# A change to a kernel

A Trainium2 kernel in raw Bass. Each change is traced through the code before it is run; then its result is given, and at the end why.

## The inputs

From the reference program:

~~~python
kernel_name = 'mk_gnn_ffn_d2_gnn_r16_4bb171'
~~~

The reference program's inputs, by name, type and shape:

~~~text
x: float32 [6250, 256]
src: int32 [100000]
dst: int32 [100000]
edge_attr_4: float32 [100000, 4]
edge_weight: float32 [100000]
L0_gnn_W1: float32 [256, 512]
L0_gnn_b1: float32 [512]
L0_gnn_W2: float32 [512, 256]
L0_gnn_b2: float32 [256]
L0_ffn_router_w: float32 [8, 256]
L0_ffn_w1: float32 [8, 256, 256]
L0_ffn_b1: float32 [8, 256]
L0_ffn_w2: float32 [8, 256, 256]
L0_ffn_b2: float32 [8, 256]
L1_gnn_mlp_w: float32 [5, 512, 256]
L1_gnn_mlp_b: float32 [5, 256]
L1_gnn_ew1: float32 [5, 1, 128]
L1_gnn_ew2: float32 [5, 3, 128]
L1_gnn_bn_g: float32 [5, 256]
L1_gnn_bn_b: float32 [5, 256]
L1_ffn_W_gat: float32 [256, 16]
L1_ffn_att_src: float32 [4, 4]
L1_ffn_att_dst: float32 [4, 4]
L1_ffn_b_gat: float32 [16]
L1_ffn_ln_gamma: float32 [16]
L1_ffn_ln_beta: float32 [16]
L1_ffn_W1: float32 [4, 256, 512]
L1_ffn_b1: float32 [4, 512]
L1_ffn_W2: float32 [4, 512, 256]
L1_ffn_b2: float32 [4, 256]
L1_ffn_edge_index: int32 [2, 65536]
~~~

## The kernel

This version passes the check below. Parts that the changes do not touch are left out, as marked.

~~~python
from contextlib import ExitStack
import concourse.bass as bass
from concourse import mybir
F32 = mybir.dt.float32
I32 = mybir.dt.int32
BF16 = mybir.dt.bfloat16
F16 = mybir.dt.float16
ALU = mybir.AluOpType
ACT = mybir.ActivationFunctionType
AX = mybir.AxisListType
ds = bass.ds
P = 128
N, D = 6250, 256
NT = -(-N // P)
NP = NT * P
FB = D // P
# ... lines 17 to 32 left out
LAYERS = 5
HEADS, XD = 4, 4
HX = HEADS * XD
# ... lines 36 to 39 left out
START = 1
TW = D + 4
AW = HEADS + HX
TRI = 3 * HEADS
GAW = AW + TRI // 2
# ... lines 45 to 52 left out
RA, RC, RD = 3, 6, 2
HW_N = 16
HCODES = HW_N * P
# ... lines 56 to 59 left out
NQ = LQ + HQ
# ... lines 61 to 75 left out
class Chain:
    def __init__(self, eng, sem, base=0):
        self.eng, self.sem, self.n = eng, sem, base
    def __call__(self, ins, wait=True):
# ... lines 80 to 83 left out
def hold(eng):
    eng.nop(nofuse=True)
class Shared:
    pass
class Space:
    def __init__(self, nc, ctx, sems, name):
        self.nc, self.ctx, self.sems, self.name = nc, ctx, sems, name
    def sb(self, name, shape, dt=F32):
        return self.ctx.enter_context(self.nc.sbuf_tensor(f"{self.name}_{name}", shape, dt))[:]
    def ps(self, name, shape):
        return self.ctx.enter_context(self.nc.psum_tensor(f"{self.name}_{name}", shape, F32))[:]
    def sem(self, name, dma=False, pool_dma=False):
        handle = self.nc.alloc_semaphore(f"{self.name}_{name}")
        if not pool_dma:
            self.sems.append(handle)
        if not (dma or pool_dma):
            self.nc.sync.sem_inc(handle, START)
        return handle
class Sort:
    def __init__(self, sp, sh, T, nchunks, key, rec, row, cw, one, cuts=(), keys=NT, win=None):
        parts, self.one, self.keys = P, one, keys
        self.sh, self.parts, self.T, self.nchunks = sh, parts, T, nchunks
# ... lines 106 to 111 left out
        self.by = self.win
# ... lines 113 to 116 left out
        self.after = sp.sb("after", [keys, nchunks])
# ... lines 118 to 123 left out
        self.link, self.summed, self.turned = sp.sem("link"), sp.sem("summed"), sp.sem("turned")
        self.after_done, self.winsum, self.rows_done = sp.sem("after_done"), sp.sem("winsum"), sp.sem("rows_done")
        self.part_done = sp.sem("part_done")
    def dve(self, nc, dve):
        sh, parts = self.sh, self.parts
        link = Chain(dve, self.link)
# ... lines 130 to 136 left out
        before, keys = link.n, self.keys
# ... lines 138 to 144 left out
        nc.vector.sem_inc(self.counted, 1)
        dve.wait_ge(self.summed, START + 1)
        link = Chain(dve, self.link, before + keys)
# ... lines 148 to 151 left out
        nc.vector.sem_inc(self.ends_done, 1)
# ... lines 153 to 164 left out
        sh = self.sh
# ... lines 166 to 174 left out
    def _place(self, nc, dve, link, t0, t1, more):
        sh, parts, n_t, before = self.sh, self.parts, t1 - t0, link.n
# ... lines 177 to 203 left out
        link = Chain(dve, self.link, before + keys * per)
# ... lines 205 to 213 left out
        nc.vector.sem_inc(self.part_done, 1)
        return link
    def pe(self, nc, pe):
        sh, parts = self.sh, self.parts
# ... lines 218 to 222 left out
        sh = self.sh
# ... lines 224 to 231 left out
class PackedSort(Sort):
    def __init__(self, sp, sh, T, key, rec, row, one, rows, srcs, win):
# ... lines 234 to 236 left out
        self.by, self.srcs = sp.sb("by", [P, T]), srcs
# ... lines 238 to 245 left out
        self.begun = self.after[:, 0:NQ // U]
# ... lines 247 to 249 left out
        self.total, self.before = sp.sb("total", [P, 1]), self.sums[:, 3 * P:3 * P + 1]
        self.at, self.over = sp.sb("at", [P, HW_N]), sp.sb("over", [P, HW_N])
        self.totalled, self.ranked = sp.sem("totalled"), sp.sem("ranked")
    def _mark(self, nc, dve, link):
        sh, row = self.sh, slice(PAIR_ROW, PAIR_ROW + 1)
# ... lines 255 to 279 left out
        nc.vector.sem_inc(self.totalled, 1)
# ... lines 281 to 289 left out
    def _tables(self, nc, dve, link):
        sh, keys, row = self.sh, self.keys, slice(PAIR_ROW, PAIR_ROW + 1)
# ... lines 292 to 311 left out
        nc.vector.sem_inc(self.marked, 1)
# ... lines 313 to 317 left out
        nc.vector.sem_inc(self.after_done, 1)
# ... lines 319 to 324 left out
        nc.vector.sem_inc(self.rows_done, 1)
# ... lines 326 to 328 left out
        nc.vector.sem_inc(self.rows_done, 1)
# ... lines 330 to 340 left out
        nc.tensor.matmul(self.before, self.sh.below, self.total, start=True, stop=True).then_inc(self.ranked, 1)
        super().pe(nc, pe)
    def _tables_pe(self, nc, pe):
        sh, keys = self.sh, self.keys
# ... lines 345 to 349 left out
        for n, by in enumerate((sh.ones[0:keys, :], self.split)):
# ... lines 351 to 357 left out
        nc.tensor.matmul(self.wide[:, 0:NQ // U], self.split, self.begun, start=True, stop=True).then_inc(self.winsum, 1)
class Scatter:
    def __init__(self, sp, T, row, rec, table, last_lanes=P):
        self.T, self.row, self.rec, self.table, self.last_lanes = T, row, rec, table, last_lanes
        self.written = [sp.sem(f"written{h}", pool_dma=True) for h in range(RINGS)]
# ... lines 363 to 387 left out
class Gather:
    def __init__(self, sp, nchunks, nodes, table, width, place=True):
        self.table, self.width = table, width
        self.turns = nchunks // SU
        self.nodes = nodes
        self.rows = [sp.sb(f"rows{s}", [P, U, width]) for s in range(S)] if place else None
        self.here = [sp.sem(f"here{s}", pool_dma=True) for s in range(S)]
        self.used = sp.sem("used")
# ... lines 396 to 405 left out
class Aggregate:
    def __init__(self, sp, sh, g, edges, cw, agg, agge=None, place=True, by=None):
        self.by = by
        self.sh, self.g, self.edges, self.cw, self.agg, self.agge = sh, g, edges, cw, agg, agge
        self.hot = [sp.sb(f"hot{s}", [P, U, P]) for s in range(S)] if place else None
        self.turns = g.turns
        self.hot_ready = sp.sem("hot_ready")
        self.bank = [sp.ps(f"bank{u}", [P, 512]) for u in range(U)]
        self.added = [sp.sem(f"added{u}") for u in range(U)]
        if agge is not None:
            self.edge_added = sp.sem("edge_added")
# ... lines 417 to 441 left out
    def _sums(self, nc, dve, it, i, s, edge_terms):
        for u, w in enumerate(windows_of(nc, mybir.EngineType.DVE, self.cw, i * SU + s * U, U)):
            dve.wait_ge(self.g.used, START + it * SU + (s * U + u + 1 + AHEAD))
            dve.wait_ge(self.added[(u - 1) % U], START + it * S + s + (u > 0))
            to = self.agg[:, :, ds(w * P, P)]
            prod = self.bank[u][:, 0:D].rearrange("p (f n) -> p f n", f=FB)
            nc.vector.tensor_tensor(to, to, prod, ALU.add).then_inc(self.added[u], 1)
# ... lines 449 to 473 left out
class PairAggregate(Aggregate):
    HALVES = 2
    def __init__(self, sp, sh, g, sort_tables, agg, agge, place, weight, listed, by, flat):
        rows = sort_tables[PAIR_ROW:PAIR_ROW + 1, :].bitcast(I32)
        super().__init__(sp, sh, g, None, rows[:, 0:NPR], agg, agge, place=False, by=by)
        self.flat, self.listed = flat, listed
        self.slots, self.land = rows[:, PAIR_SLOT:PAIR_SLOT + NPR], rows[:, PAIR_LAND:PAIR_LAND + NPR // U]
        self.free = rows[:, PAIR_FREE:PAIR_FREE + NQ // U]
        self.place, self.weight = place, weight
        self.near = [sp.sb(f"near{h}", [P, U, TW]) for h in range(self.HALVES)]
        self.attr = [sp.sb(f"attr{h}", [P, U, 4]) for h in range(self.HALVES)]
        self.raw = sp.sb("raw", [P, SU, RC])
        self.raw_here = [sp.sem(f"raw_here{s}", dma=True) for s in range(S)]
        self.landed, self.copied, self.attr_made = sp.sem("landed"), sp.sem("copied"), sp.sem("attr_made")
# ... lines 488 to 490 left out
    def dve(self, nc, dve, l, edge_terms, after_set):
        turns = self.turns_in(l)
        self._matrices(nc, dve, l, 0, 0, edge_terms)
        for i in range(turns):
            for s in range(S):
                if s + 1 < S:
                    self._matrices(nc, dve, l, i, s + 1, edge_terms)
                elif i + 1 < turns:
                    self._matrices(nc, dve, l, i + 1, 0, edge_terms)
                self._sums(nc, dve, pairs_before(l) // SU + i, i, s, edge_terms)
                after_set(i, s)
# ... lines 502 to 519 left out
        it = pairs_before(l) // SU + i
# ... lines 521 to 553 left out
    def sp(self, nc, sp, l, edge_terms):
        turns, turn0 = chunks_in(l) // SU, chunks_before(l) // SU
        def relay(i, s):
# ... lines 557 to 561 left out
            nc.sync.sem_inc(self.landed, 1)
# ... lines 563 to 583 left out
class Blocks:
    RING, LEAD = 3, 32
    def __init__(self, sp, sh, rows, take, table):
        tables = rows[PAIR_ROW:PAIR_ROW + 1, :].bitcast(I32)
        self.sh, self.table = sh, table
        self.windows, self.end = tables[:, LP:NPR], tables[:, PAIR_END:PAIR_END + NT]
        self.source, self.cell = take(P, HP), take(P, HP)
        self.codes = take(P, HCODES // 2).bitcast(F16)
        self.src_hot = [take(P, P // 2).bitcast(BF16) for _ in range(self.RING)]
        self.cell_hot = [take(P, HCODES // 2).bitcast(BF16) for _ in range(self.RING)]
        self.kept = [take(P, HCODES // 2).bitcast(F16) for _ in range(2)]
        self.zero = take(P, 1)
        self.bank = sp.ps("bank", [P, 2 * HCODES])
        self.clear, self.hots, self.paired = sp.sem("clear"), sp.sem("hots"), sp.sem("paired")
        self.taken, self.ready, self.zeroed = sp.sem("taken"), sp.sem("ready"), sp.sem("zeroed")
        self.stored = [sp.sem(f"stored{j}", dma=True) for j in range(2)]
# ... lines 600 to 605 left out
    def dve(self, nc, dve):
        nc.vector.memset(self.zero, 0.0).then_inc(self.zeroed, 1)
        for j in range(2):
            nc.vector.memset(self.half(j), 0.0).then_inc(self.clear, 1)
        for n in range(HW_N):
            ins = nc.vector.tensor_scalar(self.codes[:, n * P:(n + 1) * P], self.sh.iota, float(n * P), None, ALU.add)
        ins.then_inc(self.ready, 1)
        dve.wait_ge(self.ready, START + 1)
        for n in range(HP):
            j = n % self.RING
            if n >= self.RING:
                dve.wait_ge(self.paired, START + n - self.RING + 1)
                hold(dve)
            nc.vector.tensor_scalar(self.src_hot[j], self.codes[:, 0:P], self.source[:, n:n + 1], None, ALU.is_equal)
            nc.vector.tensor_scalar(self.cell_hot[j], self.codes, self.cell[:, n:n + 1], None,
                                    ALU.is_equal).then_inc(self.hots, 1)
# ... lines 622 to 633 left out
    def act(self, nc, act):
        act.wait_ge(self.zeroed, START + 1)
# ... lines 636 to 650 left out
    def sp(self, nc, sp):
        for w in range(NT):
            sp.wait_ge(self.taken, START + w + 1)
            hold(sp)
            sp.dma_start(self.table[w], self.kept[w % 2]).then_inc(self.stored[w % 2], 16)
        for j in range(2):
            sp.wait_ge(self.stored[j], len(range(j, NT, 2)) * 16)
class Dense:
# ... lines 659 to 664 left out
    def __init__(self, sp, sh, rows, table, blocks, banks):
        tables = rows[PAIR_ROW:PAIR_ROW + 1, :].bitcast(I32)
        self.sh, self.table, self.blocks, self.bank = sh, table, blocks, banks
        self.at = tables[:, PAIR_HEAVY:PAIR_HEAVY + HW_N]
        flat = sh.h.rearrange("p f n -> p (f n)")
        words, slot = HW_N * 3 * D // 2, self.SPAN * HCODES // 2
        self.thirds = flat[:, 0:words].bitcast(BF16).rearrange("p (k q d) -> p k q d", k=HW_N, q=3)
        self.slot = [flat[:, words + j * slot:words + (j + 1) * slot].bitcast(F16).rearrange(
            "p (w c) -> p w c", w=self.SPAN) for j in range(2)]
        at = words + 2 * slot - HW_N * D
        self.fresh = flat[:, at:at + HW_N * D].rearrange("p (k d) -> p k d", k=HW_N)
        self.fresh_here = sp.sem("dense_fresh_here", dma=True)
        self.here = [sp.sem(f"dense_here{j}", dma=True) for j in range(2)]
        self.cut, self.split = sp.sem("dense_cut"), sp.sem("dense_split")
        self.summed = sp.sem("dense_summed")
        self.scaled, self.joined = sp.sem("dense_scaled"), sp.sem("dense_joined")
# ... lines 681 to 687 left out
    def load_table(self, nc, act, l):
        for k0 in range(0, HW_N, 4):
            windows = numbers_of(nc, mybir.EngineType.Activation, self.at, k0, 4, NT - 1)
            for k, w in enumerate(windows):
                act.dma_start(self.fresh[:, k0 + k, :],
                              self.table[ds(w * P, P), 0:D]).then_inc(self.fresh_here, 16)
    def load_blocks(self, nc, act, l, g):
        n = self.width(g)
        act.dma_start(self.slot[g % 2][:, 0:n, :],
                      self.blocks[g * self.SPAN:g * self.SPAN + n].rearrange("w p c -> p w c")).then_inc(self.here[g % 2], 16)
# ... lines 698 to 732 left out
    def dve(self, nc, dve, l, i, s, settled):
# ... lines 734 to 747 left out
        for u in units:
# ... lines 749 to 754 left out
            to = self.sh.agg[:, f, at:at + n]
            nc.vector.tensor_tensor(to, to, bank, ALU.add).then_inc(self.joined, 1)
# ... lines 757 to 759 left out
class Grow:
    HB1, HB2, PRES, SLOTS1, SLOTS2, HIDS = 4, 2, 3, 3, 4, 4
    LEAD, COST1, COST2 = 64, 5.0, 1.76
    def __init__(self, sp, sh, spare, room, x0, both, x2, first, router, mixture):
        self.sh, self.tok, self.x0, self.both, self.x2 = sh, sh.agg, x0, both, x2
# ... lines 765 to 767 left out
        weights = sp.sb("weights", [P, FB * self.HB1 * P + self.HB1 * D])
# ... lines 769 to 785 left out
        self.first_here, self.head_here = sp.sem("first_here", dma=True), sp.sem("head_here", dma=True)
        self.x_here = [sp.sem(f"x_here{j}", dma=True) for j in range(2)]
        self.biases_here = sp.sem("biases_here", dma=True)
        self.expert_here = [sp.sem(f"expert_here{e}", dma=True) for e in range(XB)]
        self.both_stored = [sp.sem(f"both_stored{j}", dma=True) for j in range(2)]
        self.base_here = [sp.sem(f"base_here{j}", dma=True) for j in range(3)]
        self.x2_stored = [sp.sem(f"x2_stored{j}", dma=True) for j in range(3)]
# ... lines 793 to 800 left out
        self.link = sp.sem("link")
# ... lines 802 to 804 left out
    def sp(self, nc, sp):
        w1, b1, w2, b2 = self.first
        sp.dma_start(self.v1, w1.rearrange("(f p) h -> p f h", p=P)).then_inc(self.first_here, 16)
        sp.dma_start(self.c1, b1.rearrange("(b p) -> p b", p=P),
                     allow_slow_non_contiguous=True).then_inc(self.first_here, 16)
# ... lines 810 to 813 left out
        for f in range(FB):
            sp.dma_start(self.head[:, f, :], self.router[:, f * P:(f + 1) * P].rearrange("e p -> p e"),
                         allow_slow_non_contiguous=True).then_inc(self.head_here, 16)
        w1, b1, w2, b2 = self.mixture
        sp.dma_start(self.b1, b1.rearrange("e (b p) -> p (e b)", p=P),
                     allow_slow_non_contiguous=True).then_inc(self.biases_here, 16)
# ... lines 820 to 848 left out
        sh = self.sh
# ... lines 850 to 1111 left out
class LastFfn:
    def __init__(self, sp, sh, tok, HB, w1, b1, w2, b2, share, base, out, parts, take):
        self.tok, self.HB, self.d, self.share, self.base, self.out = tok, HB, (w1, b1, w2, b2), share, base, out
        self.parts = parts
        tiles = [take(P, GT, D) for _ in range(7)] + [sp.sb("tile", [P, GT, D])]
        self.acc, self.old = tiles[0:2], [tiles[2 + 2 * n:4 + 2 * n] for n in range(len(parts))]
        self.w1, self.w2 = sp.sb("w1", [P, FB, HB * P]), sp.sb("w2", [P, HB, D])
        self.b1, self.b2 = sp.sb("b1", [P, HB]), sp.sb("b2", [P, D])
        self.hid = [sp.sb(f"hid{j}", [P, HB, GW]) for j in range(2)]
        self.pre = [sp.ps(f"pre{j}", [P, 2, 512]) for j in range(2)]
        self.y = [sp.ps(f"y{j}", [P, 512]) for j in range(4)]
        self.loaded = sp.sem("loaded", dma=True)
        self.here, self.stored = ([sp.sem(f"{n}{j}", dma=True) for j in range(2)] for n in ("here", "stored"))
        self.pre_done, self.act_done, self.y_done = sp.sem("pre_done"), sp.sem("act_done"), sp.sem("y_done")
        self.y_used, self.part_added, self.link = sp.sem("y_used"), sp.sem("part_added"), sp.sem("link")
    def sp_load(self, nc, sp):
        w1, b1, w2, b2 = self.d
        sp.dma_start(self.w1, w1.rearrange("(f p) h -> p f h", p=P)).then_inc(self.loaded, 16)
        sp.dma_start(self.b1, b1.rearrange("(b p) -> p b", p=P), allow_slow_non_contiguous=True).then_inc(self.loaded, 16)
        sp.dma_start(self.w2, w2.rearrange("(b p) d -> p b d", p=P)).then_inc(self.loaded, 16)
        sp.dma_start(self.b2, b2.partition_broadcast(P)).then_inc(self.loaded, 16)
    def sp(self, nc, sp):
        rows = self.out.shape[0] - (NG - 1) * GW
        whole, rest = rows // P, rows % P
        def load(g):
# ... lines 1137 to 1140 left out
            for old, (table, _) in zip(self.old, self.parts):
                sp.dma_start(old[j], group_rows(table, g)).then_inc(self.here[j], 16)
# ... lines 1143 to 1158 left out
    def pe(self, nc, pe):
        HB = self.HB
# ... lines 1161 to 1181 left out
        pe.wait_ge(self.loaded, 4 * 16)
# ... lines 1183 to 1187 left out
    def act(self, nc, act):
        act.wait_ge(self.loaded, 4 * 16)
# ... lines 1190 to 1198 left out
    def dve(self, nc, dve):
        terms = len(self.parts) + 1
        dve.wait_ge(self.loaded, 4 * 16)
# ... lines 1202 to 1220 left out
class Norm:
    def __init__(self, sp, sh, src, normed=None, both=None, tok=None, head=None, head_out=None, add=None,
                 summed=None, depth=2):
        self.sh, self.src, self.normed, self.both, self.tok = sh, src, normed, both, tok
# ... lines 1225 to 1231 left out
        self.here = [sp.sem(f"here{j}", dma=True) for j in range(depth)]
        self.link, self.stored = sp.sem("link"), sp.sem("stored")
# ... lines 1234 to 1254 left out
    def sp(self, nc, sp):
        def load(g, j):
            sp.dma_start(self.x[j % self.depth], group_rows(self.src, g)).then_inc(self.here[j % self.depth], 16)
# ... lines 1258 to 1287 left out
    def dve(self, nc, dve):
        def group(g, j, i, last):
# ... lines 1290 to 1320 left out
            else:
                nc.vector.sem_inc(self.out_done, 1)
# ... lines 1323 to 1379 left out
class Degree:
    COLS = 16
    STEPS = -(-E1T // COLS)
    def __init__(self, sp, sh, win, rec, out):
        self.sh, self.win, self.rec, self.place, self.out = sh, win, rec, rec[:, :, 1], out
        bf = mybir.dt.bfloat16
        self.in_win = [sp.sb(f"in_win{j}", [P, self.COLS, NT], bf) for j in range(2)]
        self.in_place = [sp.sb(f"in_place{j}", [P, self.COLS, P], bf) for j in range(2)]
        self.away_win, self.away = sp.sb("away_win", [P, self.COLS, NT], bf), sp.sb("away", [P, self.COLS, P], bf)
        self.low, self.dinv = sp.sb("low", [NT, P]), sp.sb("dinv", [NT, P])
        bank = sp.ps("bank", [P, 512])
        self.deg, self.col = bank[0:NT, 0:P], bank[:, P:P + NT]
        self.squared, self.made, self.counted = sp.sem("squared"), sp.sem("made"), sp.sem("counted")
        self.floored, self.some_done, self.root_done = sp.sem("floored"), sp.sem("some_done"), sp.sem("root_done")
        self.inverted = sp.sem("inverted")
        self.dinv_done, self.turned = sp.sem("dinv_done"), sp.sem("turned")
        self.stored = sp.sem("stored", dma=True)
# ... lines 1397 to 1399 left out
        sh = self.sh
# ... lines 1401 to 1421 left out
    def act_step(self, nc, act, i):
# ... lines 1423 to 1431 left out
        for to, away in ((self.in_win[j], self.away_win), (self.in_place[j], self.away)):
            ins = nc.scalar.activation(to[:, 0:n, :], away[:, 0:n, :], ACT.Relu, bias=self.sh.ones[:, 0:1], scale=-1.0)
# ... lines 1434 to 1438 left out
        nc.scalar.activation(self.dinv, self.dinv, ACT.Sqrt).then_inc(self.root_done, 1)
    def sp(self, nc, sp):
# ... lines 1441 to 1454 stand in the diff
        self.a = PairAggregate(sp, sh, self.g, *pairs, by=sh.dinv_row, flat=place)
        self.g.rows = [place[:, s * U * TW:(s + 1) * U * TW].rearrange("p (u w) -> p u w", u=U) for s in range(S)]
# ... lines 1457 to 1465 stand in the diff
        self.tab = [tabled[:, k, 0:D] for k in range(2)] + [bank[:, 0:D] for bank in self.a.bank]
        self.ntab = len(self.tab)
        self.edge_banks = [self.own[:, o, 0:HW] for o in range(FB)] + [bank[:, 0:HW] for bank in self.a.bank]
# ... lines 1469 to 1476 stand in the diff
        self.ew_made, self.ew_kept = sp.sem("ew_made"), sp.sem("ew_kept")
        self.own_done, self.own_added = sp.sem("own_done"), sp.sem("own_added")
        self.dense = Dense(sp, sh, rows, table, blocks, [self.own[:, o, :] for o in range(FB)] +
# ... lines 1480 to 1482 left out
        return l * self.TILES
    def own_at(self, l, i, s):
# ... lines 1485 to 1504 stand in the diff
                sp.wait_ge(self.row_done, START + l * NT + t1)
                hold(sp)
                at = t0 % self.RING
                sp.dma_start(self.table[t0 * P:t1 * P, 0:words].rearrange("(t p) d -> p t d", p=P),
                             self.rows[:, at:at + t1 - t0, 0:words]).then_inc(self.stored[n], 16)
            self.a.sp(nc, sp, l, l == 0)
# ... lines 1511 to 1522 stand in the diff
                    ins = nc.scalar.activation(sh.agg[:, f, m * HW:(m + 1) * HW], self.zero.to_broadcast([P, HW]),
                                               ACT.Identity, bias=self.b[:, l * FB + f:l * FB + f + 1])
# ... lines 1525 to 1533 left out
        for l in range(LAYERS):
# ... lines 1535 to 1545 left out
            self.a.act(nc, act, l, l == 0, self.zero, before_set)
# ... lines 1547 to 1558 left out
    def pool(self, nc, pool):
        nc.gpsimd.memset(self.agge, 0.0).then_inc(self.edge_clear, 1)
        at = GROW_D + SPREAD_D + BUILD_D
        self.scat.pool(nc, pool, at, at + FIRST_D)
        at = at + FIRST_D
        for l in range(LAYERS):
# ... lines 1565 to 1568 left out
            if l + 1 < LAYERS:
                self.scat.pool(nc, pool, at, at + PER_D[l])
                at = at + PER_D[l]
    def pe(self, nc, pe):
        sh = self.sh
        nc.tensor.sem_inc(self.g.used, AHEAD)
        nc.tensor.sem_inc(self.a.edge_added, U)
        def nodes(l):
            w = self.w
            pe.wait_ge(self.w_here, (l + 1) * 16)
# ... lines 1579 to 1588 left out
            for f in range(FB):
                ins = nc.tensor.matmul(self.ewp, self.ewt[:, l, f, :], w[:, FB + f, :], start=(f == 0),
                                       stop=(f == FB - 1))
            ins.then_inc(self.ew_made, 1)
        def own(l, m):
            pe.wait_ge(self.own_added, START + self.own_base(l) + m)
            hold(pe)
            for o in range(FB):
# ... lines 1597 to 1600 left out
                if l:
                    ins = nc.tensor.matmul(self.own[:, o, 0:HW], self.ewm[:, o * P:(o + 1) * P],
                                           self.agge[:, ds(m * HW, HW)], start=False, stop=True)
            ins.then_inc(self.own_done, 1)
        def edge(m):
            for o in range(FB):
                n = m * FB + o
                if n >= len(self.edge_banks):
# ... lines 1609 to 1615 stand in the diff
                pe.wait_ge(self.ew_kept, START + l + 1)
            for i in range(self.a.turns_in(l)):
                for s in range(S):
# ... lines 1619 to 1629 left out
                    pe.wait_ge(self.a.added[b], START + NPR // U)
                for m in range(self.TILES):
                    edge(m)
# ... lines 1633 to 1641 stand in the diff
            for t0, t1, n in self.STORES:
                if l or t0 >= self.RING:
                    dve.wait_ge(self.stored[t0 // GT % 2], START + (l * self.STORED[t0 // GT % 2] +
# ... lines 1645 to 1656 left out
            nc.vector.tensor_copy(self.ewm, self.ewp).then_inc(self.ew_kept, 1)
# ... lines 1658 to 1684 left out
        for l in range(LAYERS):
# ... lines 1686 to 1708 left out
            link(nc.vector.tensor_tensor(sh.scale, self.bn_g[:, l * FB:(l + 1) * FB], self.rstd, ALU.mult))
            link(nc.vector.tensor_tensor(self.part, self.mv[:, :, 0], sh.scale, ALU.mult))
            nc.vector.tensor_tensor(sh.shift, self.bn_b[:, l * FB:(l + 1) * FB], self.part,
# ... lines 1712 to 1720 left out
class Shares:
    def __init__(self, sp, v, E, all_first, share, tiles=None):
        self.v, self.E, self.all_first, self.share = v, E, all_first, share
        if tiles is None:
            tiles = [sp.sb(n, [P, NT, E]) for n in ("rank", "cmp", "ex")] + [sp.sb(n, [P, NT]) for n in ("most", "total")]
        self.rank, self.cmp, self.ex, self.most, self.total = tiles
        self.low_done, self.ex_done = sp.sem("gate_low"), sp.sem("gate_ex")
    def dve(self, nc, dve, link):
        E = self.E
        wide = lambda x: x.rearrange("p (t o) -> p t o", o=1).to_broadcast([P, NT, E])
        link(nc.vector.tensor_reduce(self.most, self.v, AX.X, ALU.max))
        nc.vector.tensor_tensor(self.ex, self.v, wide(self.most), ALU.subtract).then_inc(self.low_done, 1)
        dve.wait_ge(self.ex_done, START + 1)
        if self.all_first:
            link(nc.vector.tensor_reduce(self.total, self.ex, AX.X, ALU.add))
            link(nc.vector.reciprocal(self.total, self.total))
            link(nc.vector.tensor_tensor(self.ex, self.ex, wide(self.total), ALU.mult))
        top2(nc, link, self.ex if self.all_first else self.v, self.rank, self.cmp, E)
        link(nc.vector.scalar_tensor_tensor(self.share, self.rank, 1.5, self.ex, ALU.is_lt, ALU.mult))
        link(nc.vector.tensor_reduce(self.total, self.share, AX.X, ALU.add))
        link(nc.vector.tensor_scalar(self.total, self.total, 1e-12, None, ALU.max))
        link(nc.vector.reciprocal(self.total, self.total))
        link(nc.vector.tensor_tensor(self.share, self.share, wide(self.total), ALU.mult))
# ... lines 1744 to 1746 left out
class Tail:
    EARLY, ALL = 2, 3
    HB = 4
# ... lines 1750 to 1758 left out
    def __init__(self, sp, sh, h16, table, edges, cw, share, d, weights, ys, room):
        self.sh, self.h16, self.table, self.edges, self.cw, self.d = sh, h16, table, edges, cw, d
        self.share, self.ys = share, ys
        self.w1, self.w2, self.b1, self.b2 = weights
        self.pairs = NC2 // (2 * V)
# ... lines 1764 to 1802 left out
        self.loaded, self.stored = sp.sem("loaded", dma=True), sp.sem("stored", dma=True)
# ... lines 1804 to 1823 left out
    def sp(self, nc, sp):
        for n, src in enumerate(self.d):
            sp.dma_start(self.att[:, n, :], src.partition_broadcast(P)).then_inc(self.loaded, 16)
        sp.wait_ge(self.rows_ready, START + 1)
        hold(sp)
        sp.dma_start(self.table.rearrange("(t p) w -> p t w", p=P), self.row).then_inc(self.stored, 16)
        for g in range(0, NG):
            for e in range(self.EARLY):
                sp.wait_ge(self.y_kept, START + (self.unit(g, e) + 1) * GT)
                hold(sp)
                sp.dma_start(group_rows(self.ys[e], g), self.keep).then_inc(self.y_stored, 16)
        for g in range(0, NG):
            sp.wait_ge(self.y_kept, START + (self.unit(g, self.EARLY) + 1) * GT)
            hold(sp)
            sp.dma_start(group_rows(self.ys[self.EARLY], g), self.keep).then_inc(self.y_stored, 16)
        sp.wait_ge(self.y_stored, START + NG * self.ALL * 16)
# ... lines 1840 to 1865 left out
        sh = self.sh
# ... lines 1867 to 1932 left out
        sh = self.sh
# ... lines 1934 to 2037 left out
    def _max(self, nc, dve, c, w, red):
        dve.wait_ge(self.reduced, START + c + 2)
        dve.wait_ge(self.maxed, START + c)
        to = self.top[:, ds(w, 1), :]
        nc.vector.tensor_tensor(to, to, red, ALU.max).then_inc(self.maxed, 1)
    def dve(self, nc, dve):
        sh = self.sh
        link = Chain(dve, self.link)
        dve.wait_ge(self.loaded, 5 * 16)
# ... lines 2047 to 2052 left out
        for n, to in ((0, self.row[:, :, 0:HEADS]), (1, self.node[:, :, 0:HEADS])):
# ... lines 2054 to 2076 left out
        nc.vector.sem_inc(self.reduced, 1)
        nc.vector.sem_inc(self.consts, 1)
# ... lines 2079 to 2145 left out
        def add(k, h, last=False):
# ... lines 2147 to 2149 left out
            for u, w in enumerate(windows):
                dve.wait_ge(self.summed, START + k * V + u)
                to = self.sums[:, ds(w, 1), :].rearrange("p o c -> p (o c)")
                nc.vector.tensor_tensor(to, to, self.pd[h][:, u * 32:u * 32 + AW], ALU.add).then_inc(self.summed, 1)
# ... lines 2154 to 2214 left out
class AddTurned:
    def __init__(self, sp, sh, table):
        self.sh, self.table = sh, table
        self.x = [sp.sb(f"x{j}", [P, D]) for j in range(2)]
        self.turn = sp.ps("turn", [P, 512])[:, 0:D]
        self.here = [sp.sem(f"here{j}", dma=True) for j in range(2)]
        self.turned, self.added = sp.sem("turned"), sp.sem("added")
    def sp(self, nc, sp):
        def load(t, j, n):
            sp.wait_ge(self.turned, START + t - 1) if n is None else sp.wait_ge(self.turned, START)
            hold(sp)
            sp.dma_start(self.x[j], self.table[ds(t * P, P), :]).then_inc(self.here[j], 16)
        load(0, 0, 0)
        load(1, 1, 0)
        for i in range(1, NT // 2):
            for j in range(2):
                load(i * 2 + j, j, None)
        load(NT - 1, (NT - 1) % 2, None)
# ... lines 2233 to 2241 left out
    def dve(self, nc, dve, t):
        dve.wait_ge(self.turned, START + t + 1)
        hold(dve)
        to = self.sh.agg[:, :, ds(t * P, P)]
        nc.vector.tensor_tensor(to, to, self.turn.rearrange("p (f n) -> p f n", f=FB), ALU.add).then_inc(self.added, 1)
class Spread:
    FROM = LQ // P
    def __init__(self, sp, sh, take, numbers, srcs, pair_q, pair_w, place, source, cell):
        self.sh, self.numbers, self.pair_q, self.pair_w, self.place = sh, numbers, pair_q, pair_w, place
        self.srcs, self.blocks = srcs[:, self.FROM * P:NQ], (source, cell)
# ... lines 2252 to 2263 left out
        self.made, self.taken, self.link, self.coded = sp.sem("made"), sp.sem("taken"), sp.sem("link"), sp.sem("coded")
# ... lines 2265 to 2292 left out
    def _codes(self, nc, link):
        sh, code, i, j = self.sh, self.code, self.code_i, self.code_j
# ... lines 2295 to 2303 left out
        nc.vector.sem_inc(self.coded, 1)
    def dve(self, nc, dve):
        dve.wait_ge(self.numbered, START + 1)
        link = Chain(dve, self.link)
# ... lines 2308 to 2331 left out
def program(nc, x, src, dst, edge_attr_4, edge_weight, L0_gnn_W1, L0_gnn_b1, L0_gnn_W2, L0_gnn_b2, L0_ffn_router_w,
# ... lines 2333 to 2335 left out
    table = lambda name, shape: nc.dram_tensor(name, shape, F32, kind="Internal").ap()
    x0, xn0, both1, x2, x3 = (table(n, [NP, D]) for n in ("x0", "xn0", "both1", "x2", "x3"))
    listA, listC, listD = (table(n, [P * c, r]) for n, c, r in
                           (("listA", NC1, RA), ("listC", NQ, RC), ("listD", NC2, RD)))
    dinv = table("dinv", [NT, P])
    nodesC, nodesD = table("nodesC", [NP, TW]), table("nodesD", [NP, GAW])
    blocks = nc.dram_tensor("blocks", [NT, P, HCODES], F16, kind="Internal").ap()
    parts_y = [table(f"part_y{e}", [NP, D]) for e in range(Tail.ALL)]
    lanes = lambda lst: lst.rearrange("(p c) w -> p (c w)", p=P)
    with ExitStack() as whole:
        sb = lambda name, shape, dt=F32: whole.enter_context(nc.sbuf_tensor(name, shape, dt))[:]
        sh = Shared()
        rows = sb("rows", [P, NP])
        cwD = rows[64:65, 0:NC2].bitcast(I32)
        sh.agge = rows[0:4, :]
        sh.h, sh.agg = sb("h", [P, FB, NP]), sb("agg", [P, FB, NP])
        sh.ident, sh.iota, sh.ones = (sb(n, [P, P]) for n in ("ident", "iota", "ones"))
        sh.wincol = sb("wincol", [P, 2 * NT])
        sh.src_count, sh.first = sb("src_count", [P, NT]), sb("first", [P, 1])
        sh.scale, sh.shift, sh.dinv_col = sb("scale", [P, FB]), sb("shift", [P, FB]), sb("dinv_col", [P, NT])
# ... lines 2356 to 2376 left out
        sh.chunkrow, sh.below = take(P, max(NC1, NPR)), take(P, P)
# ... lines 2378 to 2391 left out
        def setup(space):
# ... lines 2393 to 2397 left out
            zero = sp_.sb("zero", [NP - N, D])
            src_here, loaded = sp_.sem("src_here", dma=True), sp_.sem("loaded", dma=True)
            stored, listA_here = sp_.sem("stored", dma=True), sp_.sem("listA_here", dma=True)
            const, padded, recs, ready = (sp_.sem(n) for n in ("const", "padded", "recs", "ready"))
            ended = sp_.sem("ended")
            def load(sp, to, of, done):
                whole, rest = of[0:E1W * P], of[E1W * P:E1]
                if len(of.shape) == 1:
                    sp.dma_start(to[:, 0:E1W], whole.rearrange("(p t) -> p t", p=P)).then_inc(done, 16)
                    sp.dma_start(to[0:E1R, E1W:E1T], rest.rearrange("(p t) -> p t", t=1)).then_inc(done, 16)
                else:
                    sp.dma_start(to[:, 0:E1W, :], whole.rearrange("(p t) w -> p t w", p=P)).then_inc(done, 16)
                    sp.dma_start(to[0:E1R, E1W, :], rest).then_inc(done, 16)
            with nc.Block() as block:
                @block.sync
                def _(sp):
# ... lines 2414 to 2419 left out
                    for n, to in ((0, from_sb), (1, to_sb)):
                        sp.dma_start(to, L1_ffn_edge_index[n].rearrange("(p t) -> p t",
                                                                                      p=P)).then_inc(loaded, 16)
# ... lines 2423 to 2428 left out
                    sp.dma_start(x0[N:NP, :], zero).then_inc(stored, 16)
# ... lines 2430 to 2434 left out
                def _(pool):
# ... lines 2436 to 2453 left out
                    nc.gpsimd.memset(zero, 0.0).then_inc(padded, 1)
# ... lines 2455 to 2472 left out
                def _(act):
                    act.wait_ge(loaded, 8 * 16)
# ... lines 2475 to 2491 left out
        def place_first(space):
            norm = Norm(space("norm"), sh, x0, normed=xn0, depth=1)
            with ExitStack() as psum:
                numbers = space("numbers")
                bank, numbers_made = numbers.ps("bank", [P, 512]), numbers.sem("made")
                one = bank[:, 0:1]
                sortC = PackedSort(space("sortC"), sh, E1T, dst_sb, recC, rowC, one, rows, src_sb, winC)
                sortD = Sort(space("sortD"), sh, E2T, NC2, to_sb, recD, rowD, cwD, one)
# ... lines 2500 to 2521 left out
        def first_sums(space):
            sp_ = space("sums")
            edges = sp_.sb("edges", [P, NC1, RA])
            g = Gather(space("gather"), NC1, lambda c: edges.bitcast(I32)[:, c, 0:1], xn0, D)
            a = Aggregate(space("agg"), sh, g, edges, cwA, sh.agg)
            add = AddTurned(space("add"), sh, xn0)
            deg = Degree(space("deg"), sh, winC, recC, dinv)
            here, zeroed = sp_.sem("here", dma=True), sp_.sem("zeroed")
            with nc.Block() as block:
                @block.sync
                def _(sp):
                    sp.dma_start(edges.rearrange("p c w -> p (c w)"), lanes(listA)).then_inc(here, 16)
# ... lines 2534 to 2546 left out
                def _(dve):
                    nc.vector.memset(sh.agg, 0.0).then_inc(zeroed, 1)
                    dve.wait_ge(zeroed, START + 1)
# ... lines 2550 to 2558 left out
                def _(pe):
                    nc.tensor.sem_inc(g.used, AHEAD)
# ... lines 2561 to 2576 left out
        def dense(space, ffn, pool_part=None, ones=None):
# ... lines 2578 to 2600 left out
        def grow_rows(space):
            row = lambda a: a.rearrange("(o m) -> o m", o=1)
            grow = Grow(space("grow"), sh, cut(sh.h, spare_from), rows[:, PAIR_W + NPR:], x0, both1, x2,
# ... lines 2604 to 2606 left out
            with nc.Block() as block:
# ... lines 2608 to 2614 left out
                def _(pool):
                    scatC.pool(nc, pool, 0, E1T, grow.reached)
                    scatC.pool_done(pool)
                    nc.gpsimd.dma_start(listed.rearrange("p c w -> p (c w)"), lanes(listC)).then_inc(listed_here, 16)
# ... lines 2619 to 2626 left out
        def messages(space):
            sp_ = space("msg")
            edges = sp_.sb("edges", [P, NQ], I32)
# ... lines 2630 to 2635 stand in the diff
                listed = take(P, NQ, RC)
                source, cell = take(P, HP), take(P, HP)
                spread = Spread(space2("spread"), sh, take, listed[:, :, 1], listed.bitcast(I32)[:, :, 0],
                                rows[:, PAIR_Q:PAIR_Q + NPR], rows[:, PAIR_W:PAIR_W + NPR], place, source, cell)
                with nc.Block() as block:
# ... lines 2641 to 2646 stand in the diff
                        act.wait_ge(listed_here, 16)
                        hold(act)
                        nc.scalar.copy(edges, listed.bitcast(I32)[:, :, 0])
# ... lines 2650 to 2654 left out
                    @block.tensor
                    def _(pe):
                        pe.wait_ge(listed_here, 16)
# ... lines 2658 to 2663 stand in the diff
            with ExitStack() as part:
                build = Blocks(Space(nc, part, sp_.sems, "msg_blocks"), sh, rows, cut(sh.agg, NQ * RC), blocks)
                with nc.Block() as block:
# ... lines 2667 to 2676 left out
                    def _(pe):
                        build.pe(nc, pe)
                    @block.vector
# ... lines 2680 to 2687 stand in the diff
                    layers.sp(nc, sp)
                @block.scalar
# ... lines 2690 to 2700 left out
        def last_mixture(space):
            sp_ = space("gat")
            share = sp_.sb("share", [P, NT, XD])
            with ExitStack() as part:
                space2 = lambda n: Space(nc, part, sp_.sems, "gat_" + n)
                q = space2("in")
                h16, edges = q.sb("h16", [P, NT, HX]), q.sb("edges", [P, NC2, RD])
# ... lines 2708 to 2710 left out
                here, edges_here, listed = q.sem("here", dma=True), q.sem("edges_here", dma=True), q.sem("listed")
                with ExitStack() as part1:
# ... lines 2713 to 2715 left out
                    with nc.Block() as block:
                        @block.sync
                        def _(sp):
                            sp.dma_start(head, L1_ffn_W_gat.rearrange("(f p) m -> p f m", p=P)).then_inc(here, 16)
                            sp.dma_start(b1, L1_ffn_b1[0:Tail.ALL].rearrange("e (b p) -> p (e b)", p=P),
                                         allow_slow_non_contiguous=True).then_inc(here, 16)
# ... lines 2722 to 2728 left out
                            sp.dma_start(edges.rearrange("p c w -> p (c w)"),
# ... lines 2730 to 2732 left out
                        def _(pool):
                            scatD.pool(nc, pool, GROW_D + SPREAD_D + BUILD_D + FIRST_D + sum(PER_D), E2T)
                            scatD.pool_done(pool)
                            nc.gpsimd.sem_inc(listed, 1)
# ... lines 2737 to 2746 left out
                tail = Tail(space2("att"), sh, h16, nodesD, edges, cwD, share,
# ... lines 2748 to 2766 left out
            ffn = LastFfn(space("ffn"), sh, sh.h, 4, L1_ffn_W1[Tail.ALL], L1_ffn_b1[Tail.ALL], L1_ffn_W2[Tail.ALL],
                          L1_ffn_b2[Tail.ALL], share[:, :, Tail.ALL:XD], x3, out,
                          [(parts_y[e], share[:, :, e:e + 1]) for e in range(Tail.ALL)], cut(sh.agg))
            dense(space, ffn)
# ... lines 2771 to 2774 left out
_INS = ['x', 'src', 'dst', 'edge_attr_4', 'edge_weight', 'L0_gnn_W1', 'L0_gnn_b1', 'L0_gnn_W2', 'L0_gnn_b2',
        'L0_ffn_router_w', 'L0_ffn_w1', 'L0_ffn_b1', 'L0_ffn_w2', 'L0_ffn_b2', 'L1_gnn_mlp_w', 'L1_gnn_mlp_b',
        'L1_gnn_ew1', 'L1_gnn_ew2', 'L1_gnn_bn_g', 'L1_gnn_bn_b', 'L1_ffn_W_gat', 'L1_ffn_att_src', 'L1_ffn_att_dst',
# ... lines 2778 to 2794 left out
~~~

## The check

Each version is built for the chip and then run in the instruction-level simulator with its race detector on. The run must end, and the outputs must be finite and agree with the reference within bounds. A version can fail by a data race, a semaphore race, a deadlock, NaN or inf, wrong values, a read of memory that it has not written, or a refusal by the build. The simulator fills memory that was never written with NaN and refuses most reads of bytes that still belong to an earlier tile.

## Change 1, to the kernel above

~~~diff
--- before.py
+++ after.py
@@ -1441,14 +1441,42 @@
         sp.wait_ge(self.dinv_done, START + 1)
         sp.dma_start(self.out, self.dinv).then_inc(self.stored, 16)
         sp.wait_ge(self.stored, 16)
+class LayerWeights:
+    def __init__(self, sp, mlp_w, mlp_b, ew1, ew2, bn_g, bn_b):
+        self.d = mlp_w, mlp_b, ew1, ew2, bn_g, bn_b
+        self.w = sp.sb("w", [P, 2 * FB, D])
+        self.ewt, self.b = sp.sb("ewt", [P, LAYERS, FB, 4]), sp.sb("b", [P, LAYERS * FB])
+        self.bn_g, self.bn_b = (sp.sb(n, [P, LAYERS * FB]) for n in ("bn_g", "bn_b"))
+        self.loaded, self.ew_clear = sp.sem("loaded", dma=True), sp.sem("ew_clear")
+        self.w_here = sp.sem("w_here", dma=True)
+    LOADED = (3 + 1 + LAYERS) * 16
+    def mix(self, sp, l):
+        sp.dma_start(self.w, self.d[0][l].rearrange("(k p) d -> p k d", p=P)).then_inc(self.w_here, 16)
+    def dve(self, nc, dve):
+        nc.vector.memset(self.ewt, 0.0).then_inc(self.ew_clear, 1)
+    def sp(self, nc, sp):
+        mlp_w, mlp_b, ew1, ew2, bn_g, bn_b = self.d
+        self.mix(sp, 0)
+        for to, src in ((self.b, mlp_b), (self.bn_g, bn_g), (self.bn_b, bn_b)):
+            sp.dma_start(to, src.rearrange("l (f p) -> p (l f)", p=P),
+                         allow_slow_non_contiguous=True).then_inc(self.loaded, 16)
+        sp.wait_ge(self.ew_clear, START + 1)
+        hold(sp)
+        sp.dma_start(self.ewt[:, :, 0, 3], ew1.rearrange("l k p -> p (l k)"),
+                     allow_slow_non_contiguous=True).then_inc(self.loaded, 16)
+        for l in range(LAYERS):
+            sp.dma_start(self.ewt[:, l, 1, 0:3], ew2[l].rearrange("k p -> p k"),
+                         allow_slow_non_contiguous=True).then_inc(self.loaded, 16)
 class Layers:
     TILES = NP // HW
     LAST = N - (NP // HW - 1) * HW
     RING = 2 * GT
     STORES = [(g * GT, g * GT + GT, g % 2) for g in range(NG - 1)] + [(NT - GT, NT - 3, 0), (NT - 3, NT, 2)]
     STORED = (4, 3, 1)
-    def __init__(self, sp, sh, scat, edges, pairs, table, blocks, mlp_w, mlp_b, ew1, ew2, bn_g, bn_b):
-        self.sh, self.scat, self.d, self.table = sh, scat, (mlp_w, mlp_b, ew1, ew2, bn_g, bn_b), table
+    def __init__(self, sp, sh, scat, edges, pairs, table, blocks, given):
+        self.sh, self.scat, self.given, self.table = sh, scat, given, table
+        self.w, self.ewt, self.b, self.bn_g, self.bn_b = given.w, given.ewt, given.b, given.bn_g, given.bn_b
+        self.loaded, self.w_here = given.loaded, given.w_here
         self.g = FromList(sp, NQ, lambda c: edges[:, c:c + 1], table, TW, place=False)
         self.agge, rows = sh.agge, pairs[0]
         place = sp.sb("place", [P, S * U * TW])
@@ -1457,9 +1485,7 @@
         self.rows = place[:, 0:self.RING * TW].rearrange("p (t w) -> p t w", t=self.RING)
         hots = sp.sb("hots", [P, S * U * P])
         self.a.hot = [hots[:, s * U * P:(s + 1) * U * P].rearrange("p (u n) -> p u n", u=U) for s in range(S)]
-        self.w = sp.sb("w", [P, 2 * FB, D])
-        self.ewt, self.ewm = sp.sb("ewt", [P, LAYERS, FB, 4]), sp.sb("ewm", [4, D])
-        self.b, self.bn_g, self.bn_b = (sp.sb(n, [P, LAYERS * FB]) for n in ("b", "bn_g", "bn_b"))
+        self.ewm = sp.sb("ewm", [4, D])
         self.stats, self.mv = sp.sb("stats", [P, FB, self.TILES, 6]), sp.sb("mv", [P, FB, 2])
         self.rstd, self.part, self.zero = sp.sb("rstd", [P, FB]), sp.sb("part", [P, FB]), sp.sb("zero", [P, 1])
         self.own, tabled = sp.ps("own", [P, FB, 512]), sp.ps("tabled", [P, 2, 512])
@@ -1469,8 +1495,7 @@
         self.edge_made, self.edge_joined = sp.sem("edge_made"), sp.sem("edge_joined")
         self.ewp = tabled[0:4, 0, 0:D]
         self.link, self.var_done, self.root_done = sp.sem("link"), sp.sem("var_done"), sp.sem("root_done")
-        self.loaded, self.ew_clear = sp.sem("loaded", dma=True), sp.sem("ew_clear")
-        self.w_here = sp.sem("w_here", dma=True)
+        self.zeroed = sp.sem("zeroed")
         self.normed, self.cleared, self.edge_clear = sp.sem("normed"), sp.sem("cleared"), sp.sem("edge_clear")
         self.tab_done, self.row_done = sp.sem("tab_done"), sp.sem("row_done")
         self.stored = [sp.sem(f"stored{n}") for n in range(3)]
@@ -1485,20 +1510,6 @@
         n = i * S + s if l else (i if s == S - 1 else self.TILES)
         return n if n < self.TILES else None
     def sp(self, nc, sp):
-        mlp_w, mlp_b, ew1, ew2, bn_g, bn_b = self.d
-        def weights(l):
-            sp.dma_start(self.w, mlp_w[l].rearrange("(k p) d -> p k d", p=P)).then_inc(self.w_here, 16)
-        weights(0)
-        for to, src in ((self.b, mlp_b), (self.bn_g, bn_g), (self.bn_b, bn_b)):
-            sp.dma_start(to, src.rearrange("l (f p) -> p (l f)", p=P),
-                         allow_slow_non_contiguous=True).then_inc(self.loaded, 16)
-        sp.wait_ge(self.ew_clear, START + 1)
-        hold(sp)
-        sp.dma_start(self.ewt[:, :, 0, 3], ew1.rearrange("l k p -> p (l k)"),
-                     allow_slow_non_contiguous=True).then_inc(self.loaded, 16)
-        for l in range(LAYERS):
-            sp.dma_start(self.ewt[:, l, 1, 0:3], ew2[l].rearrange("k p -> p k"),
-                         allow_slow_non_contiguous=True).then_inc(self.loaded, 16)
         for l in range(LAYERS):
             words = D if l else TW
             for t0, t1, n in self.STORES:
@@ -1511,12 +1522,11 @@
             if l + 1 < LAYERS:
                 sp.wait_ge(self.own_done, START + self.own_base(l) + self.TILES)
                 hold(sp)
-                weights(l + 1)
-    LOADED = (3 + 1 + LAYERS) * 16
+                self.given.mix(sp, l + 1)
     def act(self, nc, act):
         sh = self.sh
-        act.wait_ge(self.loaded, self.LOADED)
-        act.wait_ge(self.ew_clear, START + 1)
+        act.wait_ge(self.loaded, LayerWeights.LOADED)
+        act.wait_ge(self.zeroed, START + 1)
         def clear(l):
             for m in range(self.TILES):
                 for f in range(FB):
@@ -1609,7 +1619,7 @@
                     pe.wait_ge(self.edge_joined, START + n + 1 - len(self.edge_banks))
                 nc.tensor.matmul(self.edge_banks[n % len(self.edge_banks)], self.ewm[:, o * P:(o + 1) * P],
                                  self.agge[:, m * HW:(m + 1) * HW], start=True, stop=True).then_inc(self.edge_made, 1)
-        pe.wait_ge(self.loaded, self.LOADED)
+        pe.wait_ge(self.loaded, LayerWeights.LOADED)
         for l in range(LAYERS):
             nodes(l)
             if l:
@@ -1633,9 +1643,8 @@
     def dve(self, nc, dve):
         sh = self.sh
         link = Chain(dve, self.link)
-        link(nc.vector.memset(self.zero, 0.0))
-        nc.vector.memset(self.ewt, 0.0).then_inc(self.ew_clear, 1)
-        dve.wait_ge(self.loaded, self.LOADED)
+        nc.vector.memset(self.zero, 0.0).then_inc(self.zeroed, 1)
+        dve.wait_ge(self.loaded, LayerWeights.LOADED)
         dve.wait_ge(self.edge_clear, START + 1)
         def node_rows(l):
             per = [0, 0, 0]
@@ -2630,6 +2639,8 @@
             place, weight = sp_.sb("place", [P, NPR]), sp_.sb("weight", [P, NPR])
             sh.dinv_row = sp_.sb("dinv_row", [P, NP])
             here = sp_.sem("here", dma=True)
+            given = LayerWeights(space("given"), L1_gnn_mlp_w, L1_gnn_mlp_b, L1_gnn_ew1, L1_gnn_ew2, L1_gnn_bn_g,
+                                 L1_gnn_bn_b)
             with ExitStack() as part:
                 space2 = lambda n: Space(nc, part, sp_.sems, "msg_" + n)
                 take = cut(sh.agg)
@@ -2641,6 +2652,7 @@
                     @block.sync
                     def _(sp):
                         sp.dma_start(sh.dinv_row, dinv.rearrange("t p -> (t p)").partition_broadcast(P)).then_inc(here, 16)
+                        given.sp(nc, sp)
                         sp.wait_ge(here, 16)
                     @block.scalar
                     def _(act):
@@ -2658,6 +2670,7 @@
                         spread.pe(nc, pe)
                     @block.vector
                     def _(dve):
+                        given.dve(nc, dve)
                         dve.wait_ge(listed_here, 16)
                         hold(dve)
                         spread.dve(nc, dve)
@@ -2680,8 +2693,7 @@
                     def _(dve):
                         build.dve(nc, dve)
             layers = Layers(space("layers"), sh, scatD, edges, (rows, sh.agg, sh.agge, place, weight,
-                            listC.rearrange("(p c) w -> p c w", p=P)), nodesC, blocks, L1_gnn_mlp_w, L1_gnn_mlp_b, L1_gnn_ew1,
-                            L1_gnn_ew2, L1_gnn_bn_g, L1_gnn_bn_b)
+                            listC.rearrange("(p c) w -> p c w", p=P)), nodesC, blocks, given)
             with nc.Block() as block:
                 @block.sync
                 def _(sp):
~~~

### Trace

1. Hunks in order.
 - A new class `LayerWeights` holds SBUF `w`, `ewt`, `b`, `bn_g`, `bn_b` and semaphores `loaded`, `ew_clear`, `w_here`, with `mix`, `dve` and `sp`.
 - `Layers.__init__` takes `given` and aliases five buffers and two semaphores.
 - Its own allocations go, except `ewm`; a new compute semaphore `zeroed` appears.
 - `Layers.sp` loses the first loads and the `ew_clear` wait; its per-layer reload becomes `self.given.mix(sp, l + 1)`.
 - `act` waits on `LayerWeights.LOADED` and on `zeroed`; `pe` waits on `LayerWeights.LOADED`.
 - `dve` drops the `ewt` memset and puts `zeroed` on the `zero` memset.
 - `messages` makes `given` before the spread part, calls `given.sp` and `given.dve` in the spread block, and passes `given` to `Layers`.

2. Names. `Layers` no longer has `self.d`, `self.ew_clear` or `self.LOADED`. Printed readers of these were `act` (`ew_clear`, `LOADED`), `pe` (`LOADED`), `dve` (`ew_clear`, `LOADED`) and `sp` (`self.d`); every one is rewritten or removed. `self.w`, `self.ewt`, `self.b`, `self.bn_g`, `self.bn_b`, `self.loaded`, `self.w_here` are aliased from `given`, so `pe.wait_ge(self.w_here, (l + 1) * 16)` and `bias=self.b[:, l * FB + f:...]` resolve. `LOADED` sits in the class body after `LAYERS` is defined at module level, and evaluates to (3 + 1 + 5) * 16 = 144. Parts of `Layers.act`, `pe` and `dve` are left out of the print; the hunks cover the known uses there, and nothing is guessed about the rest.

3. Lifetime of the buffers. Could `w` or `ewt` be handed to another tile between the spread block and the layers block? `given` comes from `space("given")`, the same factory that makes `space("layers")`, and is created before `with ExitStack() as part`. The temporary tiles of spread and blocks are entered on `part` and freed on its exit; `given` is not on that stack. The buffers therefore stay allocated while both parts and `Layers` run. `Blocks` carves its large buffers from `cut(sh.agg, NQ * RC)` and the rows, while `Spread` takes from `cut(sh.agg)`. Neither cut touches the new tiles.

4. Space. `w` is 4 * 256 * 4 = 4096 bytes a partition, `ewt` 5 * 2 * 4 * 4 = 160, and `b`, `bn_g`, `bn_b` 40 each: 4376 bytes in all. In the layers block the total is unchanged, since the same tiles were allocated inside `Layers`. In the spread and blocks parts it grows by 4376 bytes. There, the printed working buffers come from `take`, whereas `Layers` adds `place`, `hots`, `near`, `attr` and `raw` as real tiles on top, so the layers block is the larger of the printed ones. The sums cannot be fully formed, because constants and some constructors are left out. PSUM is not altered. Semaphores: three move, one (`zeroed`) is new, so the phase holds one more; the full count cannot be formed from the print.

5. The `ewt` clear against its DMAs. Spread's DVE begins with `nc.vector.memset(self.ewt, 0.0).then_inc(self.ew_clear, 1)`, ahead of `dve.wait_ge(listed_here, 16)`, so it needs nothing. `ew_clear` is made without `dma`, so it starts at `START` = 1 and reaches 2. SP runs the `dinv_row` DMA, `mix(0)`, three small loads, then `sp.wait_ge(self.ew_clear, START + 1)` = 2, `hold(sp)` and the `ewt` DMAs. The increment rides on the memset itself, which the Trainium skill's PSUM page names as the completion signal. First `ewt` DMA: `[:, :, 0, 3]`; then l = 0, 2, 4 each write `[:, l, 1, 0:3]`. These are disjoint elements and none precedes the clear. No cycle: SP waits only on DVE's first instruction.

6. Count of `loaded`: three loads make 48, `ew1` makes 64, five `ew2` loads make 144. Waiters use exactly 144, the full sum, so it does not matter which DMA finishes first. The skill's DMA page warns that an intermediate count proves nothing; here the final sum is awaited, and no further increment to `loaded` exists. `loaded` was created with `dma=True`, so no `START` is due, and none is in the waits.

7. Does anything clear or meet these semaphores between blocks? `loaded`, `ew_clear` and `w_here` are incremented in the spread block and waited on in the layers block. The other printed objects have their own handles under prefixes `msg_spread`, `msg_blocks`, `layers`, so no different increment reaches them. Semaphores of the temporary spaces go into `sp_.sems`, appended to the phase's list rather than released with `part`; nothing printed clears at a part's exit. The list's handling is in left-out lines, but `listed_here`, incremented in the grow block and awaited in the spread block, already carries a DMA count across blocks.

8. `w` in flight. SP leaves the spread block after `sp.wait_ge(here, 16)` without waiting for `mix(0)`. Who could touch `w` meanwhile? Only PE in `nodes(0)`, behind `w_here` >= 16. For l = 0, SP later waits `own_done` at `START + own_base(0) + TILES`, then `mix(1)` brings `w_here` to 32; PE's layer 1 waits 32. Last reload is `mix(4)` to 80. PE issued the layer-l matmuls on `w` before its `own` matmuls and the skill's TensorE page says MATMULs complete in program order, so the reload follows those reads. This order is the one that stood before; only the first load moved earlier.

9. `zero`. Formerly `link(nc.vector.memset(self.zero, 0.0))` preceded the `ew_clear` increment that ACT awaited. Now the memset itself carries `zeroed`: 1 to 2. ACT's `act.wait_ge(self.zeroed, START + 1)` waits for 2 before `self.zero.to_broadcast([P, HW])` and the bias use in `self.a.act(..., self.zero, ...)`. Does DVE itself lose a wait it needs? No printed DVE line reads `zero`. `link` starts one lower, yet `Chain` counts from its own `n`, and the other printed chain calls follow that same object, so no fixed number is missed.

10. Visibility of `ewt` zeros and `b`. PE waits 144 on `loaded` before any `ewt` matmul; the DMAs behind 144 were issued after SP observed the clear, so the untouched entries (`[..., 0, 0:3]`, `[..., 1, 3]`) are ordered through SP. ACT no longer waits on `ew_clear` but reads only `b`, which `loaded` covers. DVE reads `bn_g`, `bn_b` behind the same 144.

11. Neighbours of the added instructions. The memset on DVE precedes spread's work on other bytes. On SP the dinv load shares neither buffer nor semaphore with `given`. `here` is waited at 16 after issue, still only by its own DMA. The earlier phase's tiles at the new addresses are overwritten by DVE and SP inside a new block, as `edges` and `dinv_row` are at their addresses; the left-out grow lines hold that phase's final store waits.

12. Weighing. No fault is found. The riskiest new access is the early `ewt` DMA over the DVE clear, closed by `sp.wait_ge(self.ew_clear, START + 1)` on the memset's own increment; next is ACT's read of `zero`, closed by `act.wait_ge(self.zeroed, START + 1)`. What remains is unseen: SBUF room in the spread part and the semaphore total. The forecast is a pass.

Verdict before the run: it passes the check (chance of passing: 89 in 100).

### Result

The version failed with a semaphore race.

~~~text
SemaphoreRace: DVE (I-139732) waits for semaphore $129 p5_layers_tab_done >= 2, which can be met by PE (I-115081) (incremented it to 1), PE (I-115083) (incremented it to 2) and also by PE (I-115081) (incremented it to 1), PE (I-115083) (incremented it to 2), PE (I-115085) (incremented it to 3), PE (I-115087) (incremented it to 4), PE (I-115089) (incremented it to 5), PE (I-115091) (incremented it to 7): on hardware the wait may pass after either.
~~~

## Trying a fix

DVE waits for `tab_done` >= 2: START plus one PE increment. The message has PE alone reaching 1 and 2, then 3, 4, 5 and 7; the gap at 6 fits SP's START landing late. `sem` issues START on SP when `Layers` is made, after the blocks part. Before, SP issued the `loaded` and `w_here` DMAs after that, so `pe.wait_ge(self.loaded, ...)` also proved the STARTs done. The diff's `given.sp(nc, sp)` in the spread block lets both waits pass earlier. PE, ACT and DVE need a signal SP sends after every START. `zeroed` can carry it: START, DVE's memset and one SP increment make 3, so a wait for START + 2 counts all three. ACT's `cleared` can likewise rise before its START, since `zeroed` is made before it.

~~~diff
--- before.py
+++ after.py
@@ -1511,4 +1511,5 @@
         return n if n < self.TILES else None
     def sp(self, nc, sp):
+        nc.sync.sem_inc(self.zeroed, 1)
         for l in range(LAYERS):
             words = D if l else TW
@@ -1527,5 +1528,5 @@
         sh = self.sh
         act.wait_ge(self.loaded, LayerWeights.LOADED)
-        act.wait_ge(self.zeroed, START + 1)
+        act.wait_ge(self.zeroed, START + 2)
         def clear(l):
             for m in range(self.TILES):
@@ -1621,4 +1622,5 @@
                                  self.agge[:, m * HW:(m + 1) * HW], start=True, stop=True).then_inc(self.edge_made, 1)
         pe.wait_ge(self.loaded, LayerWeights.LOADED)
+        pe.wait_ge(self.zeroed, START + 2)
         for l in range(LAYERS):
             nodes(l)
@@ -1646,4 +1648,5 @@
         nc.vector.memset(self.zero, 0.0).then_inc(self.zeroed, 1)
         dve.wait_ge(self.loaded, LayerWeights.LOADED)
+        dve.wait_ge(self.zeroed, START + 2)
         dve.wait_ge(self.edge_clear, START + 1)
         def node_rows(l):
~~~

SP increments `zeroed` only after issuing all the STARTs of `Layers`, so the three engines regain the order that `loaded` used to give. All three increments are needed for 3, and none is left uncounted. SP waits for nothing first and DVE's memset precedes its wait, so no cycle arises. No semaphore or buffer is added. The remaining risk is a second race that this one hid, perhaps in left-out lines; a pass is likely. Chance of passing: 88 in 100.

The patched version passed the check.

The run confirms that one SP increment behind every START, awaited by PE, ACT and DVE, closes the race; no chip ran it. The patch cures the fault for the check and keeps the early loads. PE now also waits for DVE's memset of `zero`, which the order does not need. That ACT raises `cleared` rests on left-out lines, and no run tested the three waits separately.

## Why change 1 failed

The message refuses a wait that different sets of increments can meet. An increment that the wait did not count is safe when it is ordered after the wait or after the increments that the wait counted. When PE's first two increments meet this wait, SP's START is the uncounted one, and it is ordered after neither. Before the change, the wait on `loaded` protected what PE, ACT and DVE did after it. By arithmetic, a chip likely takes no harm at this wait (not run): both sets contain PE's first increment, and a late START only delays DVE.

On a chip. Only the checker objects to this; by the code and the pages no harm to the result on a chip follows (not run).

The trace in hindsight. Step 6 recounts `loaded` correctly to 144 but treats the wait only as a guard of data; its second service, as an order behind START, is visited by no step. Step 5 says `ew_clear` "starts at `START` = 1", taking START for an initial value, although `self.nc.sync.sem_inc(handle, START)` prints it as an SP increment. That was harmless for `ew_clear`, whose wait needs both of its increments, but the same reading hid the race. Step 9 repeats it with "`zeroed`: 1 to 2": DVE's memset may come before START, although a wait for 2 needs both. Step 5 also names only l = 0, 2, 4 for the `ew2` writes, although `for l in range(LAYERS)` writes all five layers, as step 6 counts; the writes are disjoint all the same.

Step 2's list of printed readers leaves out that `sp` also waited on `ew_clear`; that wait moved to `LayerWeights.sp`. Step 7 asks only whether anything clears the moved semaphores or other increments reach them, not what the move does to the layers' own. It also says that all three are waited on in the layers block, but after the change `ew_clear` is waited on only by SP in the spread block. Step 8's "only the first load moved earlier" missed that this freed PE's start. Step 10 says that the DMAs behind 144 were issued after SP saw the clear; three of the nine were issued before it, but the six that write `ewt` do follow it, so its conclusion stands. Comparing where `given.sp` runs with where `Layers(space("layers"), ...)` allocates would have shown the fault before the run. Step 12 then left only space and the semaphore total as risks.

To carry over. When loads and their completion semaphore move to an earlier block, list what else the old wait ordered: here, START increments that the loading engine itself issues for later-allocated semaphores other engines increment.
